# A change to a kernel

A Trainium2 kernel in raw Bass. Each change is traced through the code before it is run; then its result is given, and at the end why.

## The inputs

From the reference program:

~~~python
kernel_name = 'mk_gnn_preln_d1_gnn_r32_7c4d70'
_drawn_inputs = setup_inputs
def setup_inputs(seed: int=0):
    np.random.seed(seed)
    _w = jnp.asarray
    def _rec_inputs():
        import jax
        import jax.numpy as jnp
        _gk = jax.random.key(seed)
        x = -0.000202 + 1 * jax.random.normal(jax.random.fold_in(_gk, 1), (3125, 128), jnp.float32)
        _s = jax.random.randint(jax.random.fold_in(_gk, 2), (50000,), 0, 3125, jnp.int32)
        _d = jax.random.randint(jax.random.fold_in(_gk, 3), (50000,), 0, 3125, jnp.int32)
        _loop = jnp.arange(3125, dtype=jnp.int32)
        src = jnp.concatenate([_s, _d, _loop])
        dst = jnp.concatenate([_d, _s, _loop])
        _o = jnp.argsort(dst, stable=True)
        src = src[_o]
        dst = dst[_o]
        edge_attr_3 = -3.57403e-05 + 0.999761 * jax.random.normal(jax.random.fold_in(_gk, 12), (103125, 3), jnp.float32)
        return (x, src, dst, edge_attr_3)
    x, src, dst, edge_attr_3 = _rec_inputs()
    def _L0_gnn_setup():
        import jax, jax.numpy as jnp
        import numpy as np
        N_NODES = 50000
        N_EDGES = 50000
        IN_FEAT = 128
        INTER_DIM = 128
        OUT_FEAT = 128
        EDGE_DIM = 3
        LEAKY_SLOPE = 0.01
        key = jax.random.key(seed)
        k = jax.random.split(key, 7)
        h = jax.random.normal(k[0], (N_NODES, IN_FEAT), dtype=jnp.float32)
        edge_w = jax.random.normal(k[1], (N_EDGES, EDGE_DIM), dtype=jnp.float32)
        W1 = jax.random.normal(k[2], (INTER_DIM, IN_FEAT + EDGE_DIM), dtype=jnp.float32) * 0.1
        W2 = jax.random.normal(k[3], (OUT_FEAT, IN_FEAT + INTER_DIM), dtype=jnp.float32) * 0.1
        b2 = jax.random.normal(k[4], (OUT_FEAT,), dtype=jnp.float32) * 0.01
        src = jax.random.randint(k[5], (N_EDGES,), 0, N_NODES, dtype=jnp.int64) if jax.config.jax_enable_x64 else jax.random.randint(k[5], (N_EDGES,), 0, N_NODES, dtype=jnp.int32)
        dst = jax.random.randint(k[6], (N_EDGES,), 0, N_NODES, dtype=src.dtype)
        return {'h': h, 'edge_w': edge_w, 'W1': W1, 'W2': W2, 'b2': b2, 'src': src, 'dst': dst}
    _L0_gnn_all = _L0_gnn_setup()
    _L0_gnn_in = {k: v for k, v in _L0_gnn_all.items() if k in ('W1', 'W2', 'b2')}
    del _L0_gnn_all
    return {'x': x, 'src': src, 'dst': dst, 'edge_attr_3': edge_attr_3, 'L0_gnn_W1': _L0_gnn_in['W1'], 'L0_gnn_W2': _L0_gnn_in['W2'], 'L0_gnn_b2': _L0_gnn_in['b2']}
def setup_inputs(seed=0):
    import zlib
    import numpy as np
    out = dict(_drawn_inputs(seed))
    spreads = {}
    factors = {'edge_attr_3': 4.252, 'L0_gnn_b2': 8.0}
    for name, (base, spread) in spreads.items():
        noise = np.random.default_rng([zlib.crc32(name.encode()), seed]).standard_normal(out[name].shape)
        drawn = base * np.exp(spread * noise) if base else spread * noise
        out[name] = jnp.asarray(drawn.astype(out[name].dtype))
    for name, factor in factors.items():
        out[name] = (out[name] * factor).astype(out[name].dtype)
    return out
~~~

## The kernel

This version passes the check below. Lines that stand in the diff are not repeated here, as marked.

~~~python
import numpy as np
P = 128
NODES, EDGES, EDIM = 3125, 103125, 3
F = 128
SLOPE, EPS = 0.01, 1e-5
TPG = 8
GROUP = TPG * P
GROUPS = -(-EDGES // GROUP)
# ... lines 9 to 14 stand in the diff
FULL = NODES // P
REST = NODES - FULL * P
TPC = 5
CHUNKS = TILES // TPC
NPAD = TILES * P
WIN = 64
SHIFT = 6
assert NPAD >= NODES + 1 + WIN - 1
BANK = 512
SLOT_CREDIT = 2
def build(nc, x, src_cols, src_last, dst_cols, dst_rows, edge_rows, w1a, w1b, w2a, w2b, b2, proj, src_narrow, out):
    import concourse.bass as bass
    from concourse import mybir
    from contextlib import ExitStack
    fp32, bf16, i32, i16 = mybir.dt.float32, mybir.dt.bfloat16, mybir.dt.int32, mybir.dt.int16
    ALU, ACT, AX = mybir.AluOpType, mybir.ActivationFunctionType, mybir.AxisListType
    ds = bass.ds
    with ExitStack() as ctx:
        def sb(name, shape, dt=fp32):
            return ctx.enter_context(nc.sbuf_tensor(name, shape, dt))
        def sem(name):
            return ctx.enter_context(nc.semaphore(name))
        x_sb = sb("x_sb", [P, TILES, F])
        norm = sb("norm", [P, TILES, F])
        h_t = sb("h_t", [F, NPAD])
        p_sb = sb("p_sb", [P, TILES, F])
        u_sb = sb("u_sb", [P, TILES, F])
        stats = sb("stats", [P, TILES, 6])
        mv = sb("mv", [P, TILES, 2])
        std = sb("std", [P, TILES])
        rstd = sb("rstd", [P, TILES])
        eps = sb("eps", [P, 1])
        ident = sb("ident", [P, P])
        w1a_sb = sb("w1a_sb", [F, F])
        w2a_sb = sb("w2a_sb", [F, F])
        w2b_sb = sb("w2b_sb", [F, F])
        b2_all = sb("b2_all", [P, F])
        w1b_diag = sb("w1b_diag", [KE, TPG, F])
        src_sb = sb("src_sb", [P, (LAST_STAGED + 1) * TPG], i32)
        dst_i = sb("dst_i", [P, GROUPS * TPG], i32)
        dst_f = sb("dst_f", [P, GROUPS * TPG])
        dst_g = sb("dst_g", [GROUPS, GROUP], i32)
        span = sb("span", [GROUPS, 2], i32)
        trips = sb("trips", [GROUPS, 2], i32)
        meta = sb("meta", [1, GROUPS, 2], i32)
        columns = sb("columns", [P, NPAD])
        idx = sb("idx", [P, 2, TPG], i32)
        ring = sb("ring", [P, 2, TPG, F])
        edge_t = sb("edge_t", [KE, 2, P])
        t_sb = sb("t_sb", [P, 2, TPG, F])
        t_rest = sb("t_rest", [P, 2, TPG, F])
        t_low = sb("t_low", [P, 2, TPG, F], bf16)
        hot = sb("hot", [P, 2, TPG, WIN], bf16)
        hot_x = sb("hot_x", [P, TPG, WIN], bf16)
        ones_b = sb("ones_b", [P, P], bf16)
        sums = sb("sums", [F, 2, NPAD])
        last_i = sb("last_i", [GROUPS, P], i32)
        last_n = sb("last_n", [GROUPS, P], i16)
        src_all = sb("src_all", [P, 2, P], i16)
        node_of = sb("node_of", [P, TILES, P], i16)
        hot_t = sb("hot_t", [P, 2, TILES, P], bf16)
        p_parts = sb("p_parts", [P, TILES, 3, F], bf16)
        degree = sb("degree", [P, TILES])
        inv_degree = sb("inv_degree", [P, TILES])
        p_rest = norm
        res = norm
        def upper(a):
            return a.bitcast(bf16).rearrange("p (f h) -> p f h", h=2)[:, :, 1]
        ps = ctx.enter_context(nc.psum_tensor("ps", [P, 8, BANK], fp32))
        flat = ps[:, :, :].rearrange("p b c -> p (b c)")
        edge_ps = flat[:, 0:DMA_TILES * F]
        last_ps = [ps[:, 2, 0:F], ps[:, 3, 0:F]]
# ... lines 87 to 92 stand in the diff
        early, consts = sem("early"), sem("consts")
        diag_zero = sem("diag_zero")
        w1_in, w2_in, b2_in = sem("w1_in"), sem("w2_in"), sem("b2_in")
        diag_in = sem("diag_in")
        src_in, dst_in, dstg_in = sem("src_in"), sem("dst_in"), sem("dstg_in")
        stats_done, mv_done, std_done, rstd_done = sem("stats_done"), sem("mv_done"), sem("std_done"), sem("rstd_done")
        norm_done, turned, h_done = sem("norm_done"), sem("turned"), sem("h_done")
        proj_ps, proj_sb, proj_out = sem("proj_ps"), sem("proj_sb"), sem("proj_out")
        u_ps, u_done, u_biased = sem("u_ps"), sem("u_done"), sem("u_biased")
        span_done, dif_done, trips_done, meta_in, dstf_done = (
            sem("span_done"), sem("dif_done"), sem("trips_done"), sem("meta_in"), sem("dstf_done"))
        narrow_in, narrowed, narrow_out = sem("narrow_in"), sem("narrowed"), sem("narrow_out")
        parts0, rest1, parts1, parts2 = sem("parts0"), sem("rest1"), sem("parts1"), sem("parts2")
# ... lines 106 to 111 stand in the diff
            sem("edge_done"), sem("filled"), sem("picked"), sem("last_filled"), sem("hott_ready"))
# ... lines 113 to 123 stand in the diff
        x_rows = x[0:FULL * P, :].rearrange("(t p) f -> p t f", p=P)
        @block.sync
        def _(sp):
            for c in range(CHUNKS):
                t1 = min((c + 1) * TPC, FULL)
                sp.dma_start(x_sb[:, c * TPC:t1, :], x_rows[:, c * TPC:t1, :]).then_inc(x_in[c], 16)
            sp.wait_ge(rest_zero, 1)
            sp.dma_start(x_sb[0:REST, FULL, :], x[FULL * P:NODES, :]).then_inc(x_in[CHUNKS - 1], 16)
            sp.dma_start(last_i[:, :], src_last).then_inc(narrow_in, 16)
            sp.dma_start(src_sb[:, :], src_cols).then_inc(src_in, 16)
            for s in range(2):
                sp.dma_start(edge_t[:, s, :], edge_rows[s]).then_inc(edge_in[s], 16)
            sp.wait_ge(diag_zero, 1)
            for t in range(TPG):
                sp.dma_start(w1b_diag[t * EDIM:(t + 1) * EDIM, t, :], w1b).then_inc(diag_in, 16)
            sp.dma_start(dst_g[:, :], dst_rows).then_inc(dstg_in, 16)
            sp.dma_start(dst_i[:, :], dst_cols).then_inc(dst_in, 16)
            sp.wait_ge(narrowed, 1)
            sp.dma_start(src_narrow, last_n[:, :]).then_inc(narrow_out, 16)
            sp.wait_ge(narrow_out, 16)
            def load_sources(g, s):
                sp.dma_start(src_all[:, s, :], src_narrow[ds(g, 1), :].to_broadcast([P, P])).then_inc(src_all_in[s], 16)
            load_sources(0, 0)
            load_sources(1, 1)
            for c in range(CHUNKS):
                sp.wait_ge(proj_sb, c + 1)
                sp.dma_start(proj_rows[:, c * TPC:(c + 1) * TPC, :], p_sb[:, c * TPC:(c + 1) * TPC, :]).then_inc(proj_out, 16)
            sp.wait_ge(trips_done, 2)
            sp.dma_start(meta[:, :, :], trips[:, :]).then_inc(meta_in, 16)
            def load_group(g, s, last=False):
                sp.wait_ge(edge_done, g - 1)
                sp.dma_start(edge_t[:, s, :], edge_rows[ds(g, 1)].rearrange("a k e -> (a k) e")).then_inc(edge_in[s], 16)
                if not last:
                    sp.wait_ge(hott_ready, g - 1)
                    load_sources(g, s)
            with sp.Fori(1, (GROUPS - 1) // 2) as i:
                for s in range(2):
                    load_group(i * 2 + s, s)
            load_group(GROUPS - 1, 0, last=True)
            for c in range(CHUNKS):
                sp.wait_ge(fin_done, c + 1)
                t1 = min((c + 1) * TPC, FULL)
                sp.dma_start(out_rows[:, c * TPC:t1, :], res[:, c * TPC:t1, :]).then_inc(out_done, 16)
            sp.dma_start(out[FULL * P:NODES, :], res[0:REST, FULL, :]).then_inc(out_done, 16)
            sp.wait_ge(out_done, 16 * (CHUNKS + 1))
        @block.gpsimd
        def _(pool):
            nc.gpsimd.memset(x_sb[:, FULL, :], 0.0).then_inc(rest_zero, 1)
            nc.gpsimd.memset(eps[:, :], EPS).then_inc(early, 1)
            nc.gpsimd.memset(ident[:, :], 0.0).then_inc(early, 1)
            pool.wait_ge(early, 2)
            nc.gpsimd.affine_select(out=ident[:, :], in_=ident[:, :], compare_op=ALU.not_equal, fill=1.0,
                                    base=0, pattern=[[-1, P]], channel_multiplier=1).then_inc(early, 1)
            nc.gpsimd.memset(w1b_diag[:, :, :], 0.0).then_inc(diag_zero, 1)
            nc.gpsimd.iota(node_of[:, :, :], pattern=[[P, TILES], [0, P]], base=0, channel_multiplier=1,
                           allow_small_or_imprecise_dtypes=True).then_inc(consts, 1)
            nc.gpsimd.iota(columns[:, :], pattern=[[1, NPAD]], base=0, channel_multiplier=0,
                           allow_small_or_imprecise_dtypes=True).then_inc(consts, 1)
# ... lines 182 to 203 stand in the diff
                tiles = slice(c * TPC, (c + 1) * TPC)
                act.wait_ge(mv_done, c + 1)
                nc.scalar.activation(std[:, tiles], mv[:, tiles, 1], ACT.Sqrt, bias=eps[:, 0:1]).then_inc(std_done, 1)
            act.dma_start(w1a_sb[:, :], w1a).then_inc(w1_in, 16)
            act.wait_ge(early, 3)
            inverse_std(0)
            act.dma_start(w2a_sb[:, :], w2a).then_inc(w2_in, 16)
            act.dma_start(w2b_sb[:, :], w2b).then_inc(w2_in, 16)
            act.dma_start(b2_all[:, :], b2.to_broadcast([P, F])).then_inc(b2_in, 16)
            inverse_std(1)
            def transposed_relu(c):
                act.wait_ge(turned, c + 1)
                nc.scalar.activation(h_t[:, c * TPC * P:(c + 1) * TPC * P], wide[c % 2], ACT.Relu).then_inc(h_done, 1)
            def second_part(c):
                tiles = slice(c * TPC, (c + 1) * TPC)
                act.wait_ge(rest1, c + 1)
                nc.scalar.copy(p_parts[:, tiles, 1, :], p_rest[:, tiles, :]).then_inc(parts1, 1)
            PART_LAG = 3
            transposed_relu(0)
            inverse_std(2)
            for c in range(CHUNKS):
                if c + 1 < CHUNKS:
                    transposed_relu(c + 1)
                tiles = slice(c * TPC, (c + 1) * TPC)
                projected = wide[2 + c % 2].rearrange("p (t f) -> p t f", f=F)
                act.wait_ge(proj_ps, c + 1)
                nc.scalar.copy(p_sb[:, tiles, :], projected).then_inc(proj_sb, 1)
                nc.scalar.copy(p_parts[:, tiles, 0, :], projected).then_inc(parts0, 1)
                if c + 3 < CHUNKS:
                    inverse_std(c + 3)
                if c >= PART_LAG:
                    second_part(c - PART_LAG)
            def keep_u(n):
                k = min(4, TILES - 4 * n)
                act.wait_ge(u_ps, n + 1)
                nc.scalar.copy(u_sb[:, 4 * n:4 * n + k, :], ps[:, 2 + n % 2, 0:k * P].rearrange("p (t f) -> p t f", t=k)).then_inc(u_done, 1)
            def fill(g, s):
                act.wait_ge(edge_done, g + 1)
                nc.scalar.copy(ring[:, s, 0:DMA_TILES, :].rearrange("p t f -> p (t f)"), edge_ps).then_inc(filled, 1)
# ... lines 243 to 255 stand in the diff
                if not last:
                    fill_last(g, s)
            fill(0, 0)
            for c in range(CHUNKS - PART_LAG, CHUNKS):
                second_part(c)
            fill(1, 1)
            fill_last(0, 0)
            act.wait_ge(parts0, CHUNKS)
            low(0, 0, 1)
            act.wait_ge(t_ready, 1)
            fill(2, 0)
            fill_last(1, 1)
            fill_last(2, 0)
            with act.Fori(0, (GROUPS - 5) // 2) as i:
                low(i * 2 + 1, 1, i + 1)
                refill(i * 2 + 3, 1)
                low(i * 2 + 2, 0, i + 2)
                refill(i * 2 + 4, 0)
            low(GROUPS - 4, 1, (GROUPS - 3) // 2)
            refill(GROUPS - 2, 1)
            low(GROUPS - 3, 0, (GROUPS - 1) // 2)
            refill(GROUPS - 1, 0, last=True)
            for n in range(U_BEFORE):
                keep_u(n)
# ... lines 280 to 291 stand in the diff
            def normalize(c):
                tiles = slice(c * TPC, (c + 1) * TPC)
                dve.wait_ge(std_done, c + 1)
                nc.vector.reciprocal(rstd[:, tiles], std[:, tiles]).then_inc(rstd_done, 1)
                dve.wait_ge(rstd_done, c + 1)
                for t in range(c * TPC, (c + 1) * TPC):
                    nc.vector.tensor_scalar(norm[:, t, :], x_sb[:, t, :], mv[:, t, 0:1], rstd[:, t:t + 1],
                                            ALU.subtract, ALU.mult).then_inc(norm_done, 1)
            for c in range(CHUNKS):
                dve.wait_ge(x_in[c], 32 if c == CHUNKS - 1 else 16)
                for t in range(c * TPC, (c + 1) * TPC):
                    nc.vector.bn_stats(stats[:, t, :], x_sb[:, t, :]).then_inc(stats_done, 1)
                dve.wait_ge(stats_done, (c + 1) * TPC)
                for t in range(c * TPC, (c + 1) * TPC):
                    last = nc.vector.bn_aggr(mv[:, t, :], stats[:, t, :])
                last.then_inc(mv_done, 1)
                if c >= 1:
                    normalize(c - 1)
                if c == 1:
                    dve.wait_ge(narrow_in, 16)
                    nc.vector.tensor_copy(last_n[:, :], last_i[:, :]).then_inc(narrowed, 1)
            normalize(CHUNKS - 1)
            def stage(g, s):
                nc.vector.tensor_copy(idx[:, s, :], src_sb[:, ds(g * TPG, TPG)]).then_inc(staged, 1)
            dve.wait_ge(src_in, 16)
            stage(0, 0)
            stage(1, 1)
            def rest_part(c):
                tiles = slice(c * TPC, (c + 1) * TPC)
                dve.wait_ge(turned, c + 1)
                dve.wait_ge(proj_sb, c + 1)
                dve.wait_ge(parts0, c + 1)
                nc.vector.tensor_tensor(p_rest[:, tiles, :], p_sb[:, tiles, :], p_parts[:, tiles, 0, :], ALU.subtract).then_inc(rest1, 1)
            def third_part(c):
                tiles = slice(c * TPC, (c + 1) * TPC)
                dve.wait_ge(parts1, c + 1)
                nc.vector.tensor_tensor(p_parts[:, tiles, 2, :], p_rest[:, tiles, :], p_parts[:, tiles, 1, :], ALU.subtract).then_inc(parts2, 1)
            for c in range(CHUNKS - 1):
                rest_part(c)
            third_part(0)
            rest_part(CHUNKS - 1)
            for c in range(1, CHUNKS):
                third_part(c)
            def one_hot_sources(g, s, uses):
                dve.wait_ge(src_all_in[s], uses * 16)
                nc.vector.tensor_tensor(hot_t[:, s], src_all[:, s, :].unsqueeze(1).to_broadcast([P, TILES, P]),
                                        node_of[:, :, :], ALU.is_equal).then_inc(hott_ready, 1)
            dve.wait_ge(consts, 1)
            for g in range(2):
                one_hot_sources(g, g, 1)
            dve.wait_ge(dstg_in, 16)
            nc.vector.tensor_reduce(trips[:, 0:1], dst_g[:, :], AX.X, ALU.min).then_inc(span_done, 1)
            nc.vector.tensor_reduce(span[:, 1:2], dst_g[:, :], AX.X, ALU.max).then_inc(span_done, 1)
            dve.wait_ge(span_done, 2)
            nc.vector.tensor_tensor(span[:, 0:1], span[:, 1:2], trips[:, 0:1], ALU.subtract).then_inc(dif_done, 1)
            dve.wait_ge(dif_done, 1)
            nc.vector.tensor_scalar(trips[:, 1:2], span[:, 0:1], SHIFT, None, ALU.logical_shift_right).then_inc(trips_done, 2)
            dve.wait_ge(dst_in, 16)
            nc.vector.tensor_copy(dst_f[:, :], dst_i[:, :]).then_inc(dstf_done, 1)
            def one_hot(dst, g, at):
                return nc.vector.tensor_tensor(
                    dst, dst_f[:, ds(g * TPG, TPG)].unsqueeze(2).to_broadcast([P, TPG, WIN]),
                    columns[:, ds(at, WIN)].unsqueeze(1).to_broadcast([P, TPG, WIN]), ALU.is_equal)
# ... lines 355 to 360 stand in the diff
            at_reg = dve.alloc_register("at_reg")
            dve.wait_ge(dstf_done, 1)
            dve.wait_ge(meta_in, 16)
            dve.wait_ge(consts, 4)
            dve.sem_inc(summed, SLOT_CREDIT)
            first = dve.value_load(meta[0:1, 0:1, 0], min_val=0, max_val=NODES)
            one_hot(hot[:, 0], 0, first).then_inc(hot_ready, 1)
            dve.reg_mov(base_reg, first)
# ... lines 369 to 392 stand in the diff
                        dve.reg_add(at_reg, at_reg, WIN)
                        at = dve.snap(at_reg, min_val=0, max_val=NODES)
# ... lines 395 to 413 stand in the diff
            group(0, 0, 2, first=True)
            with dve.Fori(0, (GROUPS - 5) // 2) as i:
                group(i * 2 + 1, 1, i + 3)
# ... lines 417 to 440 stand in the diff
                                               x_sb[:, tiles, :].rearrange("p t f -> p (t f)"), ALU.max, ALU.add).then_inc(fin_done, 1)
        @block.tensor
        def _(pe):
            def turn(c):
                if c >= 2:
                    pe.wait_ge(h_done, c - 1)
                for j in range(TPC):
                    t = c * TPC + j
                    pe.wait_ge(norm_done, t + 1)
                    last = nc.tensor.transpose(wide[c % 2][:, j * P:(j + 1) * P], norm[:, t, :], ident[:, :])
                last.then_inc(turned, 1)
            pe.wait_ge(early, 3)
            turn(0)
            pe.wait_ge(w1_in, 16)
            for c in range(CHUNKS):
                if c + 1 < CHUNKS:
                    turn(c + 1)
                pe.wait_ge(h_done, c + 1)
                if c >= 2:
                    pe.wait_ge(proj_sb, c - 1)
                    pe.wait_ge(parts0, c - 1)
                for j in range(TPC):
                    t = c * TPC + j
                    last = nc.tensor.matmul(wide[2 + c % 2][:, j * P:(j + 1) * P], h_t[:, t * P:(t + 1) * P], w1a_sb[:, :],
                                            start=True, stop=True)
                last.then_inc(proj_ps, 1)
            def edge_part(s, whole=True):
                diag = w1b_diag[:, :, :].rearrange("k t f -> k (t f)")
                if whole:
                    nc.tensor.matmul(last_ps[s], edge_t[:, s, :], diag[:, DMA_TILES * F:TPG * F], start=True, stop=False)
                for lo, hi in ((0, BANK), (BANK, DMA_TILES * F)):
                    last = nc.tensor.matmul(edge_ps[:, lo:hi], edge_t[:, s, :], diag[:, lo:hi], start=True, stop=True)
                last.then_inc(edge_done, 1)
            def pick(s):
                for c in range(TILES):
                    for part in range(3):
                        last = nc.tensor.matmul(last_ps[s], hot_t[:, s, c, :], p_parts[:, c, part, :],
                                                start=False, stop=(c == TILES - 1 and part == 2))
                last.then_inc(picked, 1)
            def own_part(n):
                if n >= 2:
                    pe.wait_ge(u_done, n - 1)
                for j in range(min(4, TILES - 4 * n)):
                    t = 4 * n + j
                    last = nc.tensor.matmul(ps[:, 2 + n % 2, j * P:(j + 1) * P], h_t[:, t * P:(t + 1) * P], w2a_sb[:, :],
                                            start=True, stop=True)
                last.then_inc(u_ps, 1)
            pe.wait_ge(diag_in, 16 * TPG)
            pe.wait_ge(edge_in[0], 16)
            edge_part(0)
# ... lines 491 to 496 stand in the diff
            pe.wait_ge(filled, 2)
            pe.wait_ge(last_filled, 1)
            pe.wait_ge(edge_in[0], 32)
            edge_part(0)
            pe.wait_ge(hott_ready, 2)
            pick(1)
# ... lines 503 to 533 stand in the diff
                pe.wait_ge(edge_in[s], uses * 16)
                edge_part(s)
                pe.wait_ge(hott_ready, g + 1)
                pick(s)
            pe.wait_ge(hott_ready, 3)
            pick(0)
            group(0, 0)
            with pe.Fori(0, (GROUPS - 5) // 2) as i:
                next_rows(i * 2 + 3, 1, i + 2)
                group(i * 2 + 1, 1)
                next_rows(i * 2 + 4, 0, i + 3)
                group(i * 2 + 2, 0)
            next_rows(GROUPS - 2, 1, (GROUPS - 1) // 2)
            group(GROUPS - 4, 1)
# ... lines 548 to 570 stand in the diff
    import concourse.bacc as bacc
    from concourse import mybir
    from concourse.bass_utils import run_bass_kernel_spmd
    x, src, dst, edge = (np.asarray(a) for a in (x, src, dst, edge_attr_3))
    w1, w2, b2 = (np.asarray(a) for a in (L0_gnn_W1, L0_gnn_W2, L0_gnn_b2))
    src_pad = np.zeros((LAST_STAGED + 1) * GROUP, src.dtype)
    src_pad[:EDGES] = src
    dst_pad = np.full(GROUPS * GROUP, NODES, dst.dtype)
    dst_pad[:EDGES] = dst
    edge_pad = np.zeros((GROUPS * GROUP, EDIM), edge.dtype)
    edge_pad[:EDGES] = edge
    arrays = {
        "x": x,
        "src_cols": np.ascontiguousarray(src_pad.reshape(-1, P).T),
        "src_last": np.ascontiguousarray(src_pad[:GROUPS * GROUP].reshape(GROUPS, TPG, P)[:, TPG - 1]),
        "dst_cols": np.ascontiguousarray(dst_pad.reshape(-1, P).T),
        "dst_rows": dst_pad.reshape(GROUPS, GROUP),
        "edge_rows": np.ascontiguousarray(edge_pad.reshape(GROUPS, TPG, P, EDIM).transpose(0, 1, 3, 2).reshape(GROUPS, KE, P)),
        "w1a": np.ascontiguousarray(w1[:, :F].T),
        "w1b": np.ascontiguousarray(w1[:, F:].T),
        "w2a": np.ascontiguousarray(w2[:, :F].T),
        "w2b": np.ascontiguousarray(w2[:, F:].T),
        "b2": b2.reshape(1, F),
    }
    nc = bacc.Bacc("TRN2", target_bir_lowering=False, num_devices=1)
    args = [nc.dram_tensor(k, a.shape, mybir.dt.from_np(a.dtype), kind="ExternalInput").ap() for k, a in arrays.items()]
    proj = nc.dram_tensor("proj", (NPAD, F), mybir.dt.float32, kind="Internal").ap()
    src_narrow = nc.dram_tensor("src_narrow", (GROUPS, P), mybir.dt.int16, kind="Internal").ap()
    out = nc.dram_tensor("out", (NODES, F), mybir.dt.float32, kind="ExternalOutput").ap()
    build(nc, *args, proj, src_narrow, out)
    result = run_bass_kernel_spmd(nc, [arrays], core_ids=[0])
    return result.results[0]["out"]
~~~

## The check

Each version is built for the chip and then run in the instruction-level simulator with its race detector on. The run must end, and the outputs must be finite and agree with the reference within bounds. A version can fail by a data race, a semaphore race, a deadlock, NaN or inf, wrong values, a read of memory that it has not written, or a refusal by the build. The simulator fills memory that was never written with NaN and refuses most reads of bytes that still belong to an earlier tile. The race detector takes semaphore waits and drains, with what follows from them, as order. Queue order serves between TensorE's matmuls and transposes, except in the row-tile case below; on another engine it does not order a compute instruction's write after an earlier compute instruction's read, whatever the distance. It also counts as data races, when nothing orders them, two engines on one PSUM bank and 32-partition quadrant, reads included; two matmuls from different row tiles of one tiling mode into one bank and quadrant; and two Pool instructions in which different Q7 cores both read or both write the same 16 partitions, the cores being counted from each operand's start partition. A wait on an engine's compute instruction covers its earlier compute instructions. Most reads of SBUF or PSUM bytes last written under another tensor's name are refused, padding included.

## Change 1, to the kernel above

~~~diff
--- before.py
+++ after.py
@@ -9,6 +9,9 @@
 DMA_TILES = TPG - 1
 LAST_TILES = -(-(EDGES - (GROUPS - 1) * GROUP) // P)
 assert LAST_TILES < TPG
+LAST_CUT = LAST_TILES - 2
+PIECES = ((0, LAST_CUT), (LAST_CUT, LAST_TILES))
+assert LAST_CUT * P % 512 == 0
 LAST_STAGED = GROUPS + 1
 KE = TPG * EDIM
 TILES = -(-NODES // P)
@@ -87,6 +90,9 @@
         sum_ps = [flat[:, 4 * BANK:4 * BANK + 2 * WIN], flat[:, 5 * BANK:5 * BANK + 2 * WIN]]
         sum_x = flat[:, 4 * BANK + 2 * P:4 * BANK + 2 * P + 2 * WIN]
         low_ps = flat[:, 6 * BANK:8 * BANK]
+        count_ps = [ps[:, n, 0:WIN] for n in range(2)]
+        count_x = [ps[:, n, WIN:2 * WIN] for n in range(2)]
+        degree_cols = ps[:, 1, 4 * WIN:4 * WIN + TILES]
         wide = [flat[:, 2 * b * BANK:2 * b * BANK + TPC * P] for b in range(4)]
         x_in = [sem(f"x_in{c}") for c in range(CHUNKS)]
         rest_zero = sem("rest_zero")
@@ -106,6 +112,7 @@
         staged = sem("staged")
         pool_tick = sem("pool_tick")
         gathered = [sem("gathered0"), sem("gathered1")]
+        last_gathered = [sem("last_gathered0"), sem("last_gathered1")]
         edge_in = [sem("edge_in0"), sem("edge_in1")]
         src_all_in = [sem("src_all_in0"), sem("src_all_in1")]
         edge_done, filled, picked, last_filled, hott_ready = (
@@ -113,11 +120,14 @@
         low_done, t_ready, rest_ready, parts_ready, hot_ready = (
             sem("low_done"), sem("t_ready"), sem("rest_ready"), sem("parts_ready"), sem("hot_ready"))
         sums_ready, summed = sem("sums_ready"), sem("summed")
+        counts_ready, counted, all_counted = sem("counts_ready"), sem("counted"), sem("all_counted")
         xhot_ready, xsums_ready, xsummed = sem("xhot_ready"), sem("xsums_ready"), sem("xsummed")
         degree_ps, degree_done, inv_done = sem("degree_ps"), sem("degree_done"), sem("inv_done")
         fin_ps, fin_mean, fin_sum, fin_done, out_done = sem("fin_ps"), sem("fin_mean"), sem("fin_sum"), sem("fin_done"), sem("out_done")
         U_STEPS = -(-TILES // 4)
         U_BEFORE = 4
+        U_EARLY = 3
+        U_MIDDLE = 5
         block = ctx.enter_context(nc.Block())
         proj_rows = proj.rearrange("(t p) f -> p t f", p=P)
         out_rows = out[0:FULL * P, :].rearrange("(t p) f -> p t f", p=P)
@@ -182,22 +192,29 @@
             nc.gpsimd.memset(ones_b[:, :], 1.0).then_inc(consts, 1)
             nc.gpsimd.memset(sums[:, :, :], 0.0).then_inc(consts, 1)
             pool.wait_ge(proj_out, 16 * CHUNKS)
-            def gather(g, s, tiles=DMA_TILES):
+            def gather(g, s, tiles=range(DMA_TILES), last=False):
                 pool.wait_ge(staged, g + 1)
                 pool.sem_inc(pool_tick, 1)
                 pool.wait_ge(filled, g + 1)
                 pool.sem_inc(pool_tick, 1)
-                for t in range(tiles):
+                for t in tiles:
+                    signal = last_gathered[int(t >= LAST_CUT)] if last else gathered[s]
                     nc.gpsimd.indirect_dma_start(
                         ring[:, s, t, :], None, proj,
                         bass.IndirectOffsetOnAxis(ap=idx[:, s, t:t + 1], axis=0),
-                        compute_op=ALU.add).then_inc(gathered[s], 16)
+                        compute_op=ALU.add).then_inc(signal, 16)
             gather(0, 0)
             gather(1, 1)
             with pool.Fori(1, (GROUPS - 1) // 2) as i:
                 for s in range(2):
                     gather(i * 2 + s, s)
-            gather(GROUPS - 1, 0, LAST_TILES)
+            gather(GROUPS - 1, 0, range(LAST_TILES), last=True)
+            pool.wait_ge(b2_in, 16)
+            pool.wait_ge(u_done, U_STEPS)
+            for c in range(CHUNKS):
+                tiles = slice(c * TPC, (c + 1) * TPC)
+                nc.gpsimd.tensor_tensor(u_sb[:, tiles, :], u_sb[:, tiles, :],
+                                        b2_all[:, :].unsqueeze(1).to_broadcast([P, TPC, F]), ALU.add).then_inc(u_biased, 1)
         @block.scalar
         def _(act):
             def inverse_std(c):
@@ -243,13 +260,17 @@
             def fill_last(g, s):
                 act.wait_ge(picked, g + 1)
                 nc.scalar.copy(ring[:, s, DMA_TILES, :], last_ps[s]).then_inc(last_filled, 1)
-            def low(g, s, uses, tiles=TPG):
-                if tiles == TPG:
-                    act.wait_ge(last_filled, g + 1)
-                act.wait_ge(gathered[s], (uses - 1) * 16 * DMA_TILES + 16 * min(tiles, DMA_TILES))
+            def low(g, s, uses):
+                act.wait_ge(last_filled, g + 1)
+                act.wait_ge(gathered[s], uses * 16 * DMA_TILES)
                 if not (isinstance(g, int) and g == 0):
                     act.wait_ge(t_ready, g)
-                nc.scalar.mul(low_ps[:, 0:tiles * F], ring[:, s, 0:tiles].rearrange("p t f -> p (t f)"), SLOPE).then_inc(low_done, 1)
+                nc.scalar.mul(low_ps, ring[:, s].rearrange("p t f -> p (t f)"), SLOPE).then_inc(low_done, 1)
+            def last_low(n):
+                lo, hi = PIECES[n]
+                act.wait_ge(last_gathered[n], 16 * (hi - lo))
+                act.wait_ge(t_ready, GROUPS - 1)
+                nc.scalar.mul(low_ps[:, lo * F:hi * F], ring[:, 0, lo:hi].rearrange("p t f -> p (t f)"), SLOPE).then_inc(low_done, 1)
             def refill(g, s, last=False):
                 act.wait_ge(t_ready, g - 1)
                 fill(g, s)
@@ -280,12 +301,13 @@
             low(GROUPS - 2, 1, (GROUPS - 1) // 2)
             for n in range(U_BEFORE, U_STEPS):
                 keep_u(n)
-            low(GROUPS - 1, 0, (GROUPS + 1) // 2, LAST_TILES)
+            for n in range(len(PIECES)):
+                last_low(n)
             act.wait_ge(inv_done, 1)
             for c in range(CHUNKS):
                 act.wait_ge(fin_ps, c + 1)
                 for j in range(TPC):
-                    part = wide[c % 3][:, j * P:(j + 1) * P]
+                    part = wide[c % 4][:, j * P:(j + 1) * P]
                     nc.scalar.mul(part, part, inv_degree[:, c * TPC + j:c * TPC + j + 1]).then_inc(fin_mean, 1)
         @block.vector
         def _(dve):
@@ -355,6 +377,9 @@
             def accumulate(source, at):
                 part = sums[:, :, ds(at, WIN)]
                 return nc.vector.tensor_tensor(part, part, source.rearrange("p (a w) -> p a w", a=2), ALU.add)
+            def add_row(row, source, at):
+                part = sums[:, row, ds(at, WIN)]
+                return nc.vector.tensor_tensor(part, part, source, ALU.add)
             prev_reg = dve.alloc_register("prev_reg")
             base_reg = dve.alloc_register("base_reg")
             extra_reg = dve.alloc_register("extra_reg")
@@ -369,24 +394,17 @@
             dve.reg_mov(extra_reg, 0)
             dve.wait_ge(picked, 1)
             one_hot_sources(2, 0, 2)
-            def group(g, s, uses, first=False, restage=True, sources=True, last=False, tiles=TPG):
-                base = dve.snap(base_reg, min_val=0, max_val=NODES)
+            def leaky_parts(low_count, s, lo=0, hi=TPG):
+                msgs, whole, rest, least = (
+                    a[:, s, lo:hi].rearrange("p t f -> p (t f)") for a in (ring, t_sb, t_rest, t_low))
+                dve.wait_ge(low_done, low_count)
+                nc.vector.tensor_tensor(whole, msgs, low_ps[:, lo * F:hi * F], ALU.max).then_inc(t_ready, 1)
+                dve.wait_ge(t_ready, low_count)
+                nc.vector.tensor_tensor(rest, whole, upper(whole), ALU.subtract).then_inc(rest_ready, 1)
+                dve.wait_ge(rest_ready, low_count)
+                nc.vector.tensor_tensor(least, rest, upper(rest), ALU.subtract).then_inc(parts_ready, 1)
+            def extra_windows(g, base, add):
                 more = dve.value_load(meta[0:1, ds(g, 1), 1], min_val=0, max_val=NODES >> SHIFT)
-                msgs, whole, rest, least = (
-                    a[:, s, 0:tiles].rearrange("p t f -> p (t f)") for a in (ring, t_sb, t_rest, t_low))
-                dve.wait_ge(sums_ready, g + SLOT_CREDIT - 1)
-                dve.wait_ge(low_done, g + 1)
-                nc.vector.tensor_tensor(whole, msgs, low_ps[:, 0:tiles * F], ALU.max).then_inc(t_ready, 1)
-                if restage:
-                    stage(g + 2, s)
-                dve.wait_ge(t_ready, g + 1)
-                nc.vector.tensor_tensor(rest, whole, upper(whole), ALU.subtract).then_inc(rest_ready, 1)
-                dve.wait_ge(rest_ready, g + 1)
-                nc.vector.tensor_tensor(least, rest, upper(rest), ALU.subtract).then_inc(parts_ready, 1)
-                if not first:
-                    dve.wait_ge(sums_ready, g + SLOT_CREDIT)
-                    dve.wait_ge(summed, g + SLOT_CREDIT - 1)
-                    accumulate(sum_ps[1 - s], dve.snap(prev_reg, min_val=0, max_val=NODES)).then_inc(summed, 1)
                 with dve.If(more > 0):
                     dve.reg_mov(at_reg, base)
                     with dve.Fori(0, more):
@@ -395,19 +413,28 @@
                         dve.reg_add(extra_reg, extra_reg, 1)
                         extras = dve.snap(extra_reg)
                         one_hot(hot_x[:, :, :], g, at).then_inc(xhot_ready, 1)
-                        dve.wait_ge(summed, g + SLOT_CREDIT)
                         dve.wait_ge(xsums_ready, extras)
-                        accumulate(sum_x, at).then_inc(xsummed, 1)
+                        add(at).then_inc(xsummed, 1)
                         dve.wait_ge(xsummed, extras)
+            def least_node(g):
+                return dve.value_load(meta[0:1, ds(g, 1), 0], min_val=0, max_val=NODES)
+            def group(g, s, uses, first=False, sources=True):
+                base = dve.snap(base_reg, min_val=0, max_val=NODES)
+                dve.wait_ge(sums_ready, g + SLOT_CREDIT - 1)
+                leaky_parts(g + 1, s)
+                stage(g + 2, s)
+                if not first:
+                    dve.wait_ge(sums_ready, g + SLOT_CREDIT)
+                    dve.wait_ge(summed, g + SLOT_CREDIT - 1)
+                    accumulate(sum_ps[1 - s], dve.snap(prev_reg, min_val=0, max_val=NODES)).then_inc(summed, 1)
+                dve.wait_ge(summed, g + SLOT_CREDIT)
+                extra_windows(g, base, lambda at: accumulate(sum_x, at))
                 dve.reg_mov(prev_reg, base)
-                if not last:
-                    following = dve.value_load(meta[0:1, ds(g + 1, 1), 0], min_val=0, max_val=NODES)
-                    if first:
-                        one_hot(hot[:, 1 - s], g + 1, following).then_inc(hot_ready, 1)
-                    else:
-                        dve.wait_ge(sums_ready, g + SLOT_CREDIT)
-                        one_hot(hot[:, 1 - s], g + 1, following).then_inc(hot_ready, 1)
-                    dve.reg_mov(base_reg, following)
+                following = least_node(g + 1)
+                if not first:
+                    dve.wait_ge(sums_ready, g + SLOT_CREDIT)
+                one_hot(hot[:, 1 - s], g + 1, following).then_inc(hot_ready, 1)
+                dve.reg_mov(base_reg, following)
                 if sources:
                     dve.wait_ge(picked, g + 2)
                     one_hot_sources(g + 3, 1 - s, uses)
@@ -417,24 +444,38 @@
                 group(i * 2 + 2, 0, i + 3)
             group(GROUPS - 4, 1, 0, sources=False)
             group(GROUPS - 3, 0, 0, sources=False)
-            group(GROUPS - 2, 1, 0, restage=False, sources=False)
-            dve.wait_ge(b2_in, 16)
-            dve.wait_ge(u_done, U_STEPS)
-            nc.vector.tensor_tensor(u_sb[:, :, :], u_sb[:, :, :], b2_all[:, :].unsqueeze(1).to_broadcast([P, TILES, F]),
-                                    ALU.add).then_inc(u_biased, 1)
-            group(GROUPS - 1, 0, 0, restage=False, sources=False, last=True, tiles=LAST_TILES)
-            dve.wait_ge(sums_ready, GROUPS + SLOT_CREDIT)
-            dve.wait_ge(summed, GROUPS - 1 + SLOT_CREDIT)
-            accumulate(sum_ps[(GROUPS - 1) % 2], dve.snap(base_reg, min_val=0, max_val=NODES)).then_inc(summed, 1)
+            dve.wait_ge(sums_ready, GROUPS - 2 + SLOT_CREDIT)
+            dve.wait_ge(summed, GROUPS - 3 + SLOT_CREDIT)
+            accumulate(sum_ps[0], dve.snap(prev_reg, min_val=0, max_val=NODES)).then_inc(summed, 1)
+            one_hot(hot[:, 0], GROUPS - 1, least_node(GROUPS - 1)).then_inc(hot_ready, 1)
+            dve.wait_ge(summed, GROUPS - 2 + SLOT_CREDIT)
+            for n, g in enumerate((GROUPS - 2, GROUPS - 1)):
+                dve.wait_ge(counts_ready, n + 1)
+                if n > 0:
+                    dve.wait_ge(counted, n)
+                add_row(1, count_ps[n], least_node(g)).then_inc(counted, 1)
+                dve.wait_ge(counted, n + 1)
+                extra_windows(g, least_node(g), lambda at: add_row(1, count_x[n], at))
+            dve.sem_inc(all_counted, 1)
+            leaky_parts(GROUPS - 1, 1)
+            extra_windows(GROUPS - 2, least_node(GROUPS - 2), lambda at: add_row(0, sum_x[:, 0:WIN], at))
             dve.wait_ge(degree_ps, 1)
-            nc.vector.tensor_scalar(degree[:, :], low_ps[:, 0:TILES], 1.0, None, ALU.max).then_inc(degree_done, 1)
+            nc.vector.tensor_scalar(degree[:, :], degree_cols, 1.0, None, ALU.max).then_inc(degree_done, 1)
             dve.wait_ge(degree_done, 1)
             nc.vector.reciprocal(inv_degree[:, :], degree[:, :]).then_inc(inv_done, 1)
-            dve.wait_ge(u_biased, 1)
-            for c in range(CHUNKS):
-                tiles = slice(c * TPC, (c + 1) * TPC)
-                rows = wide[c % 3]
+            leaky_parts(GROUPS, 0, *PIECES[0])
+            dve.wait_ge(sums_ready, GROUPS - 1 + SLOT_CREDIT)
+            add_row(0, sum_ps[1][:, 0:WIN], least_node(GROUPS - 2)).then_inc(summed, 1)
+            leaky_parts(GROUPS + 1, 0, *PIECES[1])
+            dve.wait_ge(summed, GROUPS - 1 + SLOT_CREDIT)
+            extra_windows(GROUPS - 1, least_node(GROUPS - 1), lambda at: add_row(0, sum_x[:, 0:WIN], at))
+            dve.wait_ge(sums_ready, GROUPS + SLOT_CREDIT)
+            add_row(0, sum_ps[0][:, 0:WIN], least_node(GROUPS - 1)).then_inc(summed, 1)
+            for c in range(CHUNKS):
+                tiles = slice(c * TPC, (c + 1) * TPC)
+                rows = wide[c % 4]
                 dve.wait_ge(fin_mean, (c + 1) * TPC)
+                dve.wait_ge(u_biased, c + 1)
                 nc.vector.tensor_tensor(rows, rows, u_sb[:, tiles, :].rearrange("p t f -> p (t f)"), ALU.add).then_inc(fin_sum, 1)
                 dve.wait_ge(fin_sum, c + 1)
                 nc.vector.scalar_tensor_tensor(res[:, tiles, :].rearrange("p t f -> p (t f)"), rows, 0.0,
@@ -491,6 +532,7 @@
             pe.wait_ge(edge_in[1], 16)
             pe.wait_ge(filled, 1)
             edge_part(1)
+            pe.sem_inc(sums_ready, SLOT_CREDIT)
             pe.wait_ge(parts2, CHUNKS)
             pe.wait_ge(hott_ready, 1)
             pick(0)
@@ -503,31 +545,36 @@
             pe.wait_ge(meta_in, 16)
             pe.wait_ge(parts0, CHUNKS)
             pe.wait_ge(consts, 3)
-            pe.sem_inc(sums_ready, SLOT_CREDIT)
-            def products(dst, s, one_hots, tiles=TPG):
-                for t in range(tiles):
+            def message_sums(dst, s, one_hots, lo=0, hi=TPG, tiles=TPG):
+                for t in range(lo, hi):
                     parts = (upper(t_sb[:, s, t, :]), upper(t_rest[:, s, t, :]), t_low[:, s, t, :])
                     for n, part in enumerate(parts):
-                        nc.tensor.matmul(dst[:, 0:WIN], part, one_hots[:, t, :],
-                                         start=(t == 0 and n == 0), stop=(t == tiles - 1 and n == 2))
+                        last = nc.tensor.matmul(dst[:, 0:WIN], part, one_hots[:, t, :],
+                                                start=(t == 0 and n == 0), stop=(t == tiles - 1 and n == 2))
+                return last
+            def edge_counts(dst, one_hots, tiles=TPG):
                 for t in range(tiles):
-                    last = nc.tensor.matmul(dst[:, WIN:2 * WIN], ones_b[:, :], one_hots[:, t, :],
-                                            start=(t == 0), stop=(t == tiles - 1))
+                    last = nc.tensor.matmul(dst, ones_b[:, :], one_hots[:, t, :], start=(t == 0), stop=(t == tiles - 1))
                 return last
+            def both(dst, s, one_hots):
+                message_sums(dst, s, one_hots)
+                return edge_counts(dst[:, WIN:2 * WIN], one_hots)
             extra_reg = pe.alloc_register("pe_extra_reg")
             pe.reg_mov(extra_reg, 0)
-            def group(g, s, tiles=TPG):
+            def extra_windows(g, products):
                 more = pe.value_load(meta[0:1, ds(g, 1), 1], min_val=0, max_val=NODES >> SHIFT)
-                pe.wait_ge(summed, g + SLOT_CREDIT - 1)
-                pe.wait_ge(hot_ready, g + 1)
-                pe.wait_ge(parts_ready, g + 1)
-                products(sum_ps[s], s, hot[:, s], tiles).then_inc(sums_ready, 1)
                 with pe.If(more > 0):
                     with pe.Fori(0, more):
                         pe.reg_add(extra_reg, extra_reg, 1)
                         extras = pe.snap(extra_reg)
                         pe.wait_ge(xhot_ready, extras)
-                        products(sum_x, s, hot_x[:, :, :], tiles).then_inc(xsums_ready, 1)
+                        products().then_inc(xsums_ready, 1)
+            def group(g, s):
+                pe.wait_ge(summed, g + SLOT_CREDIT - 1)
+                pe.wait_ge(hot_ready, g + 1)
+                pe.wait_ge(parts_ready, g + 1)
+                both(sum_ps[s], s, hot[:, s]).then_inc(sums_ready, 1)
+                extra_windows(g, lambda: both(sum_x, s, hot_x))
             def next_rows(g, s, uses):
                 pe.wait_ge(filled, g)
                 pe.wait_ge(last_filled, g - 1)
@@ -548,23 +595,40 @@
             pe.wait_ge(filled, GROUPS - 1)
             pe.wait_ge(edge_in[0], (GROUPS + 1) // 2 * 16)
             edge_part(0, whole=False)
-            group(GROUPS - 3, 0)
             pe.wait_ge(last_filled, GROUPS - 1)
             pe.wait_ge(w2_in, 32)
-            for n in range(U_STEPS):
+            for n in range(U_EARLY):
                 own_part(n)
-            group(GROUPS - 2, 1)
-            group(GROUPS - 1, 0, LAST_TILES)
+            group(GROUPS - 3, 0)
+            for n in range(U_EARLY, U_MIDDLE):
+                own_part(n)
+            pe.wait_ge(filled, GROUPS)
+            for n, (g, tiles) in enumerate(((GROUPS - 2, TPG), (GROUPS - 1, LAST_TILES))):
+                pe.wait_ge(hot_ready, g + 1)
+                edge_counts(count_ps[n], hot[:, g % 2], tiles).then_inc(counts_ready, 1)
+                extra_windows(g, lambda: edge_counts(count_x[n], hot_x, tiles))
+            for n in range(U_MIDDLE, U_STEPS):
+                own_part(n)
+            pe.wait_ge(all_counted, 1)
+            for t in range(TILES):
+                last = nc.tensor.transpose(degree_cols[:, t:t + 1], sums[0:1, 1, t * P:(t + 1) * P], ident[0:1, 0:1])
+            last.then_inc(degree_ps, 1)
+            pe.wait_ge(parts_ready, GROUPS - 1)
+            message_sums(sum_ps[1], 1, hot[:, 1]).then_inc(sums_ready, 1)
+            extra_windows(GROUPS - 2, lambda: message_sums(sum_x, 1, hot_x))
+            for n, (lo, hi) in enumerate(PIECES):
+                pe.wait_ge(parts_ready, GROUPS + n)
+                last = message_sums(sum_ps[0], 0, hot[:, 0], lo, hi, LAST_TILES)
+            last.then_inc(sums_ready, 1)
+            extra_windows(GROUPS - 1, lambda: message_sums(sum_x, 0, hot_x, 0, LAST_TILES, LAST_TILES))
             pe.wait_ge(summed, GROUPS + SLOT_CREDIT)
-            for t in range(TILES):
-                last = nc.tensor.transpose(low_ps[:, t:t + 1], sums[0:1, 1, t * P:(t + 1) * P], ident[0:1, 0:1])
-            last.then_inc(degree_ps, 1)
-            for c in range(CHUNKS):
-                if c >= 3:
-                    pe.wait_ge(fin_done, c - 2)
+            pe.wait_ge(inv_done, 1)
+            for c in range(CHUNKS):
+                if c >= 4:
+                    pe.wait_ge(fin_done, c - 3)
                 for j in range(TPC):
                     t = c * TPC + j
-                    last = nc.tensor.matmul(wide[c % 3][:, j * P:(j + 1) * P], sums[:, 0, t * P:(t + 1) * P], w2b_sb[:, :],
+                    last = nc.tensor.matmul(wide[c % 4][:, j * P:(j + 1) * P], sums[:, 0, t * P:(t + 1) * P], w2b_sb[:, :],
                                             start=True, stop=True)
                 last.then_inc(fin_ps, 1)
 def kernel(x, src, dst, edge_attr_3, L0_gnn_W1, L0_gnn_W2, L0_gnn_b2):
~~~

### Trace

1. Inventory, in diff order.
 - Constants: GROUPS = 101, LAST_TILES = 6, LAST_CUT = 4, PIECES = (0,4),(4,6).
 - PSUM names: `count_ps[n]` and `count_x[n]` in bank n, `degree_cols` in bank 1 columns 256..280.
 - Semaphores: `last_gathered` x2, `counts_ready`, `counted`, `all_counted`. U_EARLY = 3, U_MIDDLE = 5.
 - Pool: `gather` signals by piece; the bias add on `u_sb` moves here.
 - ACT: `low` loses its tile count; `last_low` is added; final `wide[c % 4]`.
 - DVE: `add_row`, `leaky_parts`, `extra_windows`, `least_node`, a shorter `group`, a new tail.
 - PE: earlier `sem_inc(sums_ready, 2)`, split products, a reordered tail, `wide[c % 4]`.

2. Last gather. Tiles 0..3 put 4 x 16 = 64 on `last_gathered[0]`, tiles 4..5 put 32 on `last_gathered[1]`. `last_low` waits `16 * (hi - lo)` = 64 and 32. Several DMAs share each semaphore, but each wait asks for the full total, so no partial count can satisfy it. Even groups 0..98 leave `gathered[0]` at 50 x 112, matching `low(98, 0, 50)`.

3. Pool bias add. Operands are fp32 in SBUF, [128, 5, 128], in place with a broadcast `b2_all`; GpSimd touches no PSUM here. It waits `b2_in` 16 and `u_done` 7, so all `keep_u` writes have landed. Every instruction starts at partition 0, so the same Q7 core owns the same partitions. The two waits deleted from DVE are the ones now on Pool. DVE reads behind `dve.wait_ge(u_biased, c + 1)`.

4. Counts of the leaky chain. Groups 0..98 bring `low_done`, `t_ready`, `rest_ready` and `parts_ready` to 99. Then `leaky_parts(100, 1)`, `(101, 0, 0, 4)` and `(102, 0, 4, 6)` bring 100, 101, 102. ACT supplies `low_done` 100 by `low(99)`, 101 and 102 by `last_low`. PE waits `parts_ready` 100, 101, 102. These agree.

5. Can `last_low(1)` collide with DVE reading piece 0? Piece 0 is `low_ps[:, 0:512]`, bank 6; piece 1 is columns 512..767, bank 7. Different banks do not collide. Both pieces wait `t_ready` 100, the last DVE read of the whole `low_ps` for group 99.

6. Early credit. `pe.sem_inc(sums_ready, SLOT_CREDIT)` now precedes the picks. It releases `dve.wait_ge(sums_ready, g + SLOT_CREDIT - 1)` for groups 0 and 1 only. Group 0 still waits `low_done` 1, and t_sb, t_rest and t_low have no earlier reader. Value 3 still needs group 0's matmuls, so the next wait keeps its meaning.

7. Ordinary group, g = 50. PE leaves `sums_ready` at g + 3 = 53; DVE accumulates 49, making `summed` 52, then waits `summed` 52 before extras. That wait left the inner loop and now stands before the first `xhot_ready`. Thus PE cannot write `sum_x` in bank 4 while DVE still reads the preceding group's bank 4. The following `one_hot` still waits `sums_ready` 52, closing the `hot` slot's earlier PE reads. `stage` comes later but still after `low_done`, which follows the gathers' `idx` reads.

8. Is there a cycle around the early own parts? PE issues `own_part(0..2)` before group 98; part 2 waits `u_done` 1. ACT reaches `keep_u(0)` after `refill(100)`, which needs `edge_done` 101 (already issued by PE) and `t_ready` 99. The latter comes from DVE's group 98, whose first wait is `sums_ready` 99, group 96's sums. PE has passed those. Next, `keep_u(3)` needs part 3, after PE group 98, which needs only DVE's group 98. Parts 5 and 6 wait `u_done` 4 and 5; `keep_u(4)` follows `low(99)`, independent of counts. No cycle appears. Banks 2 and 3 are free by `pe.wait_ge(last_filled, GROUPS - 1)`, group 99's evacuation.

9. DVE tail start. It waits `sums_ready` 101 (group 98) and `summed` 100, accumulates group 98 to 101, then writes `hot[:, 0]` for group 100. PE's group 98 reads of that slot are finished. `hot_ready` becomes 101, as PE asks. The same wait clears t_sb and t_rest slots 0 and 1.

10. Counts. PE waits `filled` 101 before bank 0 or 1, so ACT's `edge_ps` read is over. For n = 0, DVE reads bank 0 after `counts_ready` 1 and waits `counted` 1 before any `xhot_ready`; PE's `count_x[0]` matmuls in bank 0 follow that. While DVE reads bank 0, PE can only move to bank 1. For n = 1 the same holds in bank 1. Each chain starts with start=True and completes before the other starts in its bank.

11. Does `dve.sem_inc(all_counted, 1)` fire before the adds land? A sequencer increment alone is no completion signal. Here `dve.wait_ge(counted, n + 1)` and each trip's `dve.wait_ge(xsummed, extras)` come before it, so all row 1 writes are complete. PE's transposes then read row 1 while DVE writes only row 0. Bank 1 has no other user until `degree_ps`.

12. Extra-window order. DVE runs counts 99, counts 100, messages 99, messages 100; PE runs the same four. Both registers increment once per trip from the same `meta`, so `xhot_ready` and `xsums_ready` pair up.

13. Messages. Group 99 writes bank 5; its extras use bank 4, whose group 98 read ended with `summed` 101. DVE finishes those extras before `leaky_parts(101)`, which gates PE's first piece in bank 4. The two pieces are consecutive on PE with one start, at t = 0, and one stop, at t = 5; no other start reaches bank 4 between them. DVE meanwhile reads bank 5 behind `sums_ready` 102, making `summed` 102. Group 100's extras follow `summed` 102, and its main add waits `sums_ready` 103. Row 0 therefore never has two unordered read-modify-writes.

14. Final output. PE waits `summed` 103 and `inv_done` 1. `inv_done` closes DVE's degree read in bank 1. `summed` 103 follows `low_done` 102, later on ACT than `keep_u(6)`, so banks 2 and 3 are drained; banks 4 to 7 were last read by DVE before it. Chunk 4 reuses `wide[0]` after `fin_done` 1. The degree transposes stay one-row inputs with output [128, 1], and bank 1's count matmuls are complete through `all_counted`.

15. Weighing: no count is off, each new region is written before its first read, and operands are legal. The riskiest new access is the degree transpose in bank 1 beside count reads; `pe.wait_ge(all_counted, 1)`, standing after completed DVE waits, closes it. The forecast is a pass.

Verdict before the run: it passes the check (chance of passing: 88 in 100).

### Result

The version passed the check.

## Why change 1 passed

A near version failed with a data race:

~~~text
PsumBankConflict: PSUM bank conflict (core 0): DVE READ(ps) and the earlier PE WRITE(ps) both use PSUM bank 1, partitions 0-31, and nothing orders them: the earlier instruction is PE instruction #11054 and engine DVE is only synchronized with PE instructions through #11048.
Prior Instruction I-2600 :  PE Matmult out=[dt.float32@ps_set+576:[[4096, 128], [1, 64]]] in=[dt.bfloat16@hot_set+320:[[1024, 128], [1, 64]], dt.bfloat16@ones_b_set:[[128, 128], [1, 128]]] start_tensor_calc=False stop_tensor_calc=True tile_size=(128, 128) tile_position=(0, 0)  update:S[counts_ready]++1
[cut]
~~~

From that version to this one:

~~~diff
--- before.py
+++ after.py
@@ -91,6 +91,6 @@
         sum_x = flat[:, 4 * BANK + 2 * P:4 * BANK + 2 * P + 2 * WIN]
         low_ps = flat[:, 6 * BANK:8 * BANK]
-        count_ps = [ps[:, 1, n * WIN:(n + 1) * WIN] for n in range(2)]
-        count_x = ps[:, 1, 2 * WIN:3 * WIN]
+        count_ps = [ps[:, n, 0:WIN] for n in range(2)]
+        count_x = [ps[:, n, WIN:2 * WIN] for n in range(2)]
         degree_cols = ps[:, 1, 4 * WIN:4 * WIN + TILES]
         wide = [flat[:, 2 * b * BANK:2 * b * BANK + TPC * P] for b in range(4)]
@@ -456,5 +456,5 @@
                 add_row(1, count_ps[n], least_node(g)).then_inc(counted, 1)
                 dve.wait_ge(counted, n + 1)
-                extra_windows(g, least_node(g), lambda at: add_row(1, count_x, at))
+                extra_windows(g, least_node(g), lambda at: add_row(1, count_x[n], at))
             dve.sem_inc(all_counted, 1)
             leaky_parts(GROUPS - 1, 1)
@@ -607,5 +607,5 @@
                 pe.wait_ge(hot_ready, g + 1)
                 edge_counts(count_ps[n], hot[:, g % 2], tiles).then_inc(counts_ready, 1)
-                extra_windows(g, lambda: edge_counts(count_x, hot_x, tiles))
+                extra_windows(g, lambda: edge_counts(count_x[n], hot_x, tiles))
             for n in range(U_MIDDLE, U_STEPS):
                 own_part(n)
~~~

The easiest place to break is the pair of edge-count products. PE signals `counts_ready` for group 99. If that group has no extra windows, PE then goes straight on to the counts of group 100, because DVE gives `hot_ready` 101 before its first count read. No wait holds PE until DVE has finished its first count read. Only the bank keeps the two apart: `count_ps = [ps[:, n, 0:WIN] for n in range(2)]` puts group 99 in bank 0 and group 100 in bank 1. `count_x[n]` stays in the matching bank, behind `dve.wait_ge(counted, n + 1)`.

The near version kept both counts in bank 1. Its message names a PE write at `ps_set+576`, which is 512 + 64, its `count_ps[1]`, with `counts_ready` as its update. DVE was synchronized through #11048 against #11054. The gap of six equals `LAST_TILES`, so the DVE read is likely the first `add_row`, released by `counts_ready` 1.

The deciding rule is in the message and in the Trainium skill's PSUM page: two engines on one bank and 32-partition quadrant need an order, reads included, even at different columns. The later degree transposes in bank 1 wait for `all_counted`, which follows the completed `counted` and `xsummed` waits.

The trace in hindsight. The forecast was right. Step 10 decided it: it separates the DVE count read from the next counts by bank, and the near version's run shows that separation is needed. One phrase there is false: "PE can only move to bank 1". If group 100 has no extra windows, PE can also run `own_part(5)` and `own_part(6)`, in banks 3 and 2, before `all_counted`; these are disjoint from bank 0, so the conclusion stands. Step 7 also slips in its example: group 49 uses slot 1, so its sums lie in bank 5, not bank 4. Bank 4's earlier read there is group 48's, closed by `pe.wait_ge(summed, g + SLOT_CREDIT - 1)`; the phrase as written fits odd groups. Step 15 ranks the degree transpose as the riskiest access, while the near version failed at the count matmuls. The recounted semaphore values (`sums_ready` 101 to 103, `summed` 101 to 103, `low_done` 102) agree with the code. The pass settles, in the simulator, the doubt about a cycle in step 8; a chip run is not run.

To carry over. When a reordering lets PE start a second product while another engine may still read the first, check that the two results lie in different PSUM banks or 32-partition quadrants, or that a wait orders them; different columns of one bank and quadrant are not enough.
